# DLRM recommendation tower in raw Bass: embedding lookup by one-hot matmul and by indirect gather, pairwise interactions on the PE array, and a three-layer MLP, software-pipelined over four chunks with hand-placed semaphores

A Trainium2 kernel in raw Bass, reviewed for correctness before it was run.

## The reference

~~~python
import numpy as np
import jax
import jax.numpy as jnp
def _softmax(x, axis=-1):
    return jax.nn.softmax(x, axis=axis)
def _gelu(x):
    return jax.nn.gelu(x, approximate=True)
def _silu(x):
    return jax.nn.silu(x)
def _sigmoid(x):
    return jax.nn.sigmoid(x)
def _layernorm(x, axis=-1, eps=1e-05):
    m = jnp.mean(x, axis=axis, keepdims=True)
    v = jnp.var(x, axis=axis, keepdims=True)
    return (x - m) / jnp.sqrt(v + eps)
def _scatter_add(tgt, idx, src, axis=0):
    return tgt.at[idx].add(src)
def _segment_sum(src, seg, n):
    return jax.ops.segment_sum(src, seg, n)
kernel_name = 'mk_dlrm_tower_d1_rec_r8_ae7144'
def setup_inputs(seed: int=0):
    np.random.seed(seed)
    _w = jnp.asarray
    def _rec_inputs():
        import jax
        import jax.numpy as jnp
        _tk = jax.random.key(seed)
        ids = jnp.stack([jax.random.randint(jax.random.fold_in(_tk, 200 + f), (2048,), 0, v, jnp.int32) for f, v in enumerate([1250, 1250, 1000, 125000, 12500, 1000, 1250, 1250, 12500, 1250, 1000, 1250, 1000, 1000, 1000, 1000, 1250, 1250, 12500, 1000, 1250, 12500, 1250, 1000, 12500, 1000])], axis=1)
        tbl_0 = 0.05 * jax.random.normal(jax.random.fold_in(_tk, 500 + 0), (1250, 128), jnp.float32)
        tbl_1 = 0.05 * jax.random.normal(jax.random.fold_in(_tk, 500 + 1), (1250, 128), jnp.float32)
        tbl_2 = 0.05 * jax.random.normal(jax.random.fold_in(_tk, 500 + 2), (1000, 128), jnp.float32)
        tbl_3 = 0.05 * jax.random.normal(jax.random.fold_in(_tk, 500 + 3), (125000, 128), jnp.float32)
        tbl_4 = 0.05 * jax.random.normal(jax.random.fold_in(_tk, 500 + 4), (12500, 128), jnp.float32)
        tbl_5 = 0.05 * jax.random.normal(jax.random.fold_in(_tk, 500 + 5), (1000, 128), jnp.float32)
        tbl_6 = 0.05 * jax.random.normal(jax.random.fold_in(_tk, 500 + 6), (1250, 128), jnp.float32)
        tbl_7 = 0.05 * jax.random.normal(jax.random.fold_in(_tk, 500 + 7), (1250, 128), jnp.float32)
        tbl_8 = 0.05 * jax.random.normal(jax.random.fold_in(_tk, 500 + 8), (12500, 128), jnp.float32)
        tbl_9 = 0.05 * jax.random.normal(jax.random.fold_in(_tk, 500 + 9), (1250, 128), jnp.float32)
        tbl_10 = 0.05 * jax.random.normal(jax.random.fold_in(_tk, 500 + 10), (1000, 128), jnp.float32)
        tbl_11 = 0.05 * jax.random.normal(jax.random.fold_in(_tk, 500 + 11), (1250, 128), jnp.float32)
        tbl_12 = 0.05 * jax.random.normal(jax.random.fold_in(_tk, 500 + 12), (1000, 128), jnp.float32)
        tbl_13 = 0.05 * jax.random.normal(jax.random.fold_in(_tk, 500 + 13), (1000, 128), jnp.float32)
        tbl_14 = 0.05 * jax.random.normal(jax.random.fold_in(_tk, 500 + 14), (1000, 128), jnp.float32)
        tbl_15 = 0.05 * jax.random.normal(jax.random.fold_in(_tk, 500 + 15), (1000, 128), jnp.float32)
        tbl_16 = 0.05 * jax.random.normal(jax.random.fold_in(_tk, 500 + 16), (1250, 128), jnp.float32)
        tbl_17 = 0.05 * jax.random.normal(jax.random.fold_in(_tk, 500 + 17), (1250, 128), jnp.float32)
        tbl_18 = 0.05 * jax.random.normal(jax.random.fold_in(_tk, 500 + 18), (12500, 128), jnp.float32)
        tbl_19 = 0.05 * jax.random.normal(jax.random.fold_in(_tk, 500 + 19), (1000, 128), jnp.float32)
        tbl_20 = 0.05 * jax.random.normal(jax.random.fold_in(_tk, 500 + 20), (1250, 128), jnp.float32)
        tbl_21 = 0.05 * jax.random.normal(jax.random.fold_in(_tk, 500 + 21), (12500, 128), jnp.float32)
        tbl_22 = 0.05 * jax.random.normal(jax.random.fold_in(_tk, 500 + 22), (1250, 128), jnp.float32)
        tbl_23 = 0.05 * jax.random.normal(jax.random.fold_in(_tk, 500 + 23), (1000, 128), jnp.float32)
        tbl_24 = 0.05 * jax.random.normal(jax.random.fold_in(_tk, 500 + 24), (12500, 128), jnp.float32)
        tbl_25 = 0.05 * jax.random.normal(jax.random.fold_in(_tk, 500 + 25), (1000, 128), jnp.float32)
        _rk = jax.random.fold_in(_tk, 7)
        r_dense_features = -0.000292821 + 1.00034 * jax.random.normal(jax.random.fold_in(_rk, 101), (2048, 128), jnp.float32)
        W_top1 = 0.0405887 * jax.random.normal(jax.random.fold_in(_tk, 801), (607, 512), jnp.float32)
        W_top2 = 0.0441942 * jax.random.normal(jax.random.fold_in(_tk, 802), (512, 256), jnp.float32)
        W_top3 = 0.0625 * jax.random.normal(jax.random.fold_in(_tk, 803), (256, 1), jnp.float32)
        b_top1 = jnp.zeros((512,), jnp.float32)
        b_top2 = jnp.zeros((256,), jnp.float32)
        return (r_dense_features, ids, tbl_0, tbl_1, tbl_2, tbl_3, tbl_4, tbl_5, tbl_6, tbl_7, tbl_8, tbl_9, tbl_10, tbl_11, tbl_12, tbl_13, tbl_14, tbl_15, tbl_16, tbl_17, tbl_18, tbl_19, tbl_20, tbl_21, tbl_22, tbl_23, tbl_24, tbl_25, W_top1, b_top1, W_top2, b_top2, W_top3)
    r_dense_features, ids, tbl_0, tbl_1, tbl_2, tbl_3, tbl_4, tbl_5, tbl_6, tbl_7, tbl_8, tbl_9, tbl_10, tbl_11, tbl_12, tbl_13, tbl_14, tbl_15, tbl_16, tbl_17, tbl_18, tbl_19, tbl_20, tbl_21, tbl_22, tbl_23, tbl_24, tbl_25, W_top1, b_top1, W_top2, b_top2, W_top3 = _rec_inputs()
    def _L0_rec_setup():
        import jax, jax.numpy as jnp
        import numpy as np
        F = 26
        _TRIU_I, _TRIU_J = np.triu_indices(F + 1, k=1)
        key = jax.random.key(seed)
        k1, k2 = jax.random.split(key)
        B, D = (4096, 128)
        dense_features = jax.random.normal(k1, (B, D), dtype=jnp.float32)
        sparse_features = jax.random.normal(k2, (B, F, D), dtype=jnp.float32)
        return {'dense_features': dense_features, 'sparse_features': sparse_features}
    _L0_rec_all = _L0_rec_setup()
    _L0_rec_in = {k: v for k, v in _L0_rec_all.items() if k in ()}
    del _L0_rec_all
    return {'r_dense_features': r_dense_features, 'ids': ids, 'tbl_0': tbl_0, 'tbl_1': tbl_1, 'tbl_2': tbl_2, 'tbl_3': tbl_3, 'tbl_4': tbl_4, 'tbl_5': tbl_5, 'tbl_6': tbl_6, 'tbl_7': tbl_7, 'tbl_8': tbl_8, 'tbl_9': tbl_9, 'tbl_10': tbl_10, 'tbl_11': tbl_11, 'tbl_12': tbl_12, 'tbl_13': tbl_13, 'tbl_14': tbl_14, 'tbl_15': tbl_15, 'tbl_16': tbl_16, 'tbl_17': tbl_17, 'tbl_18': tbl_18, 'tbl_19': tbl_19, 'tbl_20': tbl_20, 'tbl_21': tbl_21, 'tbl_22': tbl_22, 'tbl_23': tbl_23, 'tbl_24': tbl_24, 'tbl_25': tbl_25, 'W_top1': W_top1, 'b_top1': b_top1, 'W_top2': W_top2, 'b_top2': b_top2, 'W_top3': W_top3}
def reference(r_dense_features, ids, tbl_0, tbl_1, tbl_2, tbl_3, tbl_4, tbl_5, tbl_6, tbl_7, tbl_8, tbl_9, tbl_10, tbl_11, tbl_12, tbl_13, tbl_14, tbl_15, tbl_16, tbl_17, tbl_18, tbl_19, tbl_20, tbl_21, tbl_22, tbl_23, tbl_24, tbl_25, W_top1, b_top1, W_top2, b_top2, W_top3):
    import jax
    import jax.numpy as jnp
    def _L0_rec_ref(dense_features, sparse_features):
        import jax, jax.numpy as jnp
        import numpy as np
        F = 26
        _TRIU_I, _TRIU_J = np.triu_indices(F + 1, k=1)
        combined = jnp.concatenate([dense_features[:, None, :], sparse_features], axis=1)
        interactions = jnp.einsum('bfd,bgd->bfg', combined, combined)
        interactions_flat = interactions[:, _TRIU_I, _TRIU_J]
        return jnp.concatenate([dense_features, interactions_flat], axis=1)
    e = jnp.stack([tbl_0[ids[:, 0]], tbl_1[ids[:, 1]], tbl_2[ids[:, 2]], tbl_3[ids[:, 3]], tbl_4[ids[:, 4]], tbl_5[ids[:, 5]], tbl_6[ids[:, 6]], tbl_7[ids[:, 7]], tbl_8[ids[:, 8]], tbl_9[ids[:, 9]], tbl_10[ids[:, 10]], tbl_11[ids[:, 11]], tbl_12[ids[:, 12]], tbl_13[ids[:, 13]], tbl_14[ids[:, 14]], tbl_15[ids[:, 15]], tbl_16[ids[:, 16]], tbl_17[ids[:, 17]], tbl_18[ids[:, 18]], tbl_19[ids[:, 19]], tbl_20[ids[:, 20]], tbl_21[ids[:, 21]], tbl_22[ids[:, 22]], tbl_23[ids[:, 23]], tbl_24[ids[:, 24]], tbl_25[ids[:, 25]]], axis=1)
    z = _L0_rec_ref(r_dense_features, e)
    z = z.reshape(z.shape[0], -1)
    h = jnp.concatenate([z, r_dense_features], axis=1)
    h = jnp.maximum(h @ W_top1 + b_top1, 0.0)
    h = jnp.maximum(h @ W_top2 + b_top2, 0.0)
    y = h @ W_top3
    return y
_drawn_inputs = setup_inputs
def setup_inputs(seed=0):
    import zlib
    import numpy as np
    out = dict(_drawn_inputs(seed))
    spreads = {'b_top1': (0.0, 0.1), 'b_top2': (0.0, 0.1)}
    factors = {}
    for name, (base, spread) in spreads.items():
        noise = np.random.default_rng([zlib.crc32(name.encode()), seed]).standard_normal(out[name].shape)
        drawn = base * np.exp(spread * noise) if base else spread * noise
        out[name] = jnp.asarray(drawn.astype(out[name].dtype))
    for name, factor in factors.items():
        out[name] = (out[name] * factor).astype(out[name].dtype)
    return out
~~~

## The kernel

A first version; none has passed the check yet.

The kernel computes the whole tower in one launch, 512 samples per chunk. Seven 1000-row tables stay in SBUF as a float32r high and low part and are read by one-hot matmuls; the other nineteen are gathered row by row with indirect DMA. Four samples share each Gram matmul, and their diagonal blocks are copied out by ScalarE and VectorE in separate PSUM quadrants, transposed and packed into the 351 pairs. The three-layer MLP follows, with the two copies of the dense features folded into one weight block.

~~~python
from contextlib import ExitStack
import concourse.bass as bass
from concourse import mybir
F32 = mybir.dt.float32
F32R = mybir.dt.float32r
I32 = mybir.dt.int32
U32 = mybir.dt.uint32
ALU = mybir.AluOpType
ACT = mybir.ActivationFunctionType
P = 128
LOOKUP_TABLES = [2, 5, 10, 12, 13, 14, 15]
def build(nc, aps, out):
    ids = aps["ids"]
    B, NTAB = ids.shape
    D = aps["r_dense_features"].shape[1]
    assert D == P
    F = NTAB + 1
    H1 = aps["W_top1"].shape[1]
    H2 = aps["W_top2"].shape[1]
    PAIRS = F * (F - 1) // 2
    TILE = P
    HALF = 2 * TILE
    CHUNK = 2 * HALF
    NCHUNK = B // CHUNK
    NTILE = B // TILE
    NL = len(LOOKUP_TABLES)
    GATHER_TABLES = [f for f in range(NTAB) if f not in LOOKUP_TABLES]
    NG = len(GATHER_TABLES)
    ROWS_PER_PART = aps[f"tbl_{LOOKUP_TABLES[0]}"].shape[0] // 125
    VP = 125
    KT = ROWS_PER_PART
    assert all(aps[f"tbl_{f}"].shape[0] == VP * KT for f in LOOKUP_TABLES)
    QUAD = 4
    QW = 32
    NA = F - 1
    GROUPS_STEP = 8
    STEPS = HALF // QUAD // GROUPS_STEP
    PER_BANK = 4
    K_PAIR = [(k, min(P, PAIRS - k)) for k in range(0, PAIRS, P)]
    T_BANKS = 8
    A_OF = [range(NA * b // T_BANKS, NA * (b + 1) // T_BANKS) for b in range(T_BANKS)]
    PAIR0 = [F * a - a * (a + 1) // 2 for a in range(F)]
    FEAT = [0] + [f + 1 for f in GATHER_TABLES]
    XGROUPS = [list(range(g, min(g + 4, len(FEAT)))) for g in range(1, len(FEAT), 4)]
    USES_X = 1 + len(XGROUPS)
    USES_MLP = T_BANKS + len(K_PAIR) + H1 // P + H2 // P + 1
    USES_HALF = 2 * USES_X + NL
    USES = 2 * USES_HALF + USES_MLP
    BASE = NTILE // 4 + NL
    assert USES % 2 == 0 and NL <= STEPS and B % CHUNK == 0
    def x_done(c, t):
        h, q = divmod(t, 2)
        between = 0 if q == 0 or (h == 1 and isinstance(c, int) and c == NCHUNK - 1) else min(NL, STEPS // 2)
        return c * USES + BASE + h * USES_HALF + USES_X * (q + 1) + between
    def lookup_done(c, h, m):
        return c * USES + BASE + h * USES_HALF + USES_X * (1 if m < STEPS // 2 else 2) + m + 1
    def runs(slots):
        i = 0
        while i < len(slots):
            n = 1
            while i + n < len(slots) and slots[i + n] - slots[i + n - 1] == slots[min(i + 1, len(slots) - 1)] - slots[i]:
                n += 1
            yield i, slots[i], (slots[i + 1] - slots[i] if n > 1 else 1), n
            i += n
    with ExitStack() as ctx:
        def sb(name, shape, dt=F32):
            return ctx.enter_context(nc.sbuf_tensor(name, shape, dt))
        def sem(name):
            return ctx.enter_context(nc.semaphore(name))
        ident = sb("ident", [P, P])
        ident_r = sb("ident_r", [P, P], F32R)
        ids_t = sb("ids_t", [NTAB, B], F32R)
        ids_tile = sb("ids_tile", [P, 4, NTAB], I32)
        vrow_i = sb("vrow_i", [VP, KT], I32)
        vrow = sb("vrow", [VP, KT])
        table_hi = sb("table_hi", [VP, NL, KT, D], F32R)
        table_lo = sb("table_lo", [VP, NL, KT, D], F32R)
        onehot = sb("onehot", [VP, 2, KT, HALF], F32R)
        rows = sb("rows", [P, 2, 1 + NG, D])
        XT = [sb(f"xt{h}", [D, HALF, QW]) for h in range(2)]
        A = sb("A", [P, NA, P])
        pairs_or_h1 = sb("pairs_or_h1", [P, max(QUAD * PAIRS, H1 // P * CHUNK)])
        pairs_t_or_h2 = sb("pairs_t_or_h2", [P, max(len(K_PAIR), H2 // P) * CHUNK])
        dense_t = sb("dense_t", [D, CHUNK])
        w1_dense = sb("w1_dense", [D, H1])
        w1_pair = sb("w1_pair", [P, len(K_PAIR), H1])
        w2 = sb("w2", [P, H1 // P, H2])
        w3 = sb("w3", [P, H2 // P])
        b1 = sb("b1", [P, H1 // P])
        b2 = sb("b2", [P, H2 // P])
        pairs = pairs_or_h1[:, 0:QUAD * PAIRS].rearrange("p (j x) -> p j x", j=QUAD)
        h1 = pairs_or_h1[:, 0:H1 // P * CHUNK].rearrange("p (n s) -> p n s", s=CHUNK)
        pairs_t = pairs_t_or_h2[:, 0:len(K_PAIR) * CHUNK].rearrange("p (k s) -> p k s", s=CHUNK)
        h2 = pairs_t_or_h2[:, 0:H2 // P * CHUNK].rearrange("p (n s) -> p n s", s=CHUNK)
        y_row = pairs_t_or_h2[0:1, H2 // P * CHUNK:(H2 // P + 1) * CHUNK]
        raw = A[:].rearrange("p a s -> p (a s)")[0:VP, 0:2 * KT * D].rearrange("p (u k d) -> p u k d", u=2, k=KT)
        spare = A[:].rearrange("p a s -> p (a s)")[:, 2 * KT * D:]
        ids_all = dense_t[:, 0:NTILE * NTAB].bitcast(I32).rearrange("p (t f) -> p t f", f=NTAB)
        w1_again = spare[:, 0:H1]
        ids_f = spare[:, H1:H1 + NTILE * NTAB].rearrange("p (t f) -> p t f", f=NTAB)
        ring = ctx.enter_context(nc.psum_tensor("ring", [P, 2, 512], F32))
        idb = ctx.enter_context(nc.psum_tensor("idb", [P, 2, 512], F32))
        gram = ctx.enter_context(nc.psum_tensor("gram", [P, 2, 2, 512], F32))
        ids_landed = sem("ids_landed")
        ids_slot = [sem(f"ids_slot{t}") for t in range(4)]
        rows_landed = [sem(f"rows_landed{q}") for q in range(2)]
        dense_landed = [sem(f"dense_landed{q}") for q in range(2)]
        weights_landed = sem("weights_landed")
        raw_landed = [sem(f"raw_landed{u}") for u in range(2)]
        const_ready = sem("const_ready")
        cleared = sem("cleared")
        ids_f_ready = sem("ids_f_ready")
        ident_r_ready = sem("ident_r_ready")
        vrow_ready = sem("vrow_ready")
        hi_ready = sem("hi_ready")
        lo_ready = sem("lo_ready")
        w1_ready = sem("w1_ready")
        filled = sem("filled")
        emptied = sem("emptied")
        idb_ready = sem("idb_ready")
        onehot_ready = sem("onehot_ready")
        gram_ready = sem("gram_ready")
        gram_act = sem("gram_act")
        gram_dve = sem("gram_dve")
        y_stored = sem("y_stored")
        tiles_begun = sem("tiles_begun")
        block = ctx.enter_context(nc.Block())
        def product_views(h, s, j):
            g0 = (h * STEPS + s) * GROUPS_STEP
            dst = A[QW * j:QW * j + F, :, g0:g0 + GROUPS_STEP].rearrange("b a (u g) -> b u g a", g=PER_BANK)
            src = gram[QW * j:QW * j + F, s % 2, :, 0:PER_BANK * QUAD * NA].rearrange(
                "b u (g x) -> b u g x", g=PER_BANK)[:, :, :, NA * j:NA * (j + 1)]
            return dst, src
        @block.sync
        def _(sp):
            def load_ids(c, t):
                src = ids[bass.ds(c * CHUNK + t * TILE, TILE), :]
                sp.dma_start(ids_tile[:, t, :], src).then_inc(ids_slot[t], 16)
            def load_dense(c, t):
                src = aps["r_dense_features"][bass.ds(c * CHUNK + t * TILE, TILE), :]
                sp.dma_start(rows[:, t % 2, 0, :], src).then_inc(dense_landed[t % 2], 16)
            def tiles(c, ts, more_ids=True):
                for dc, t in ts:
                    sp.wait_ge(filled, x_done(c + dc - (1 if t < 2 else 0), (t + 2) % 4))
                    load_dense(c + dc, t)
            for t in range(4):
                load_ids(0, t)
            sp.dma_start(ids_all[:], ids.rearrange("(t p) f -> p t f", p=P)).then_inc(ids_landed, 16)
            load_dense(0, 0)
            load_dense(0, 1)
            sp.wait_ge(cleared, 1)
            for j, f in enumerate(LOOKUP_TABLES):
                if j >= 2:
                    sp.wait_ge(hi_ready, j - 1)
                    sp.wait_ge(lo_ready, j - 1)
                sp.dma_start(raw[:, j % 2], aps[f"tbl_{f}"].rearrange("(p k) d -> p k d", k=KT)).then_inc(raw_landed[j % 2], 16)
            W1, W2 = aps["W_top1"], aps["W_top2"]
            sp.dma_start(w1_dense[:], W1[0:D, :]).then_inc(weights_landed, 16)
            sp.dma_start(w1_again[:], W1[D + PAIRS:2 * D + PAIRS, :]).then_inc(weights_landed, 16)
            for k, (k0, w) in enumerate(K_PAIR):
                sp.dma_start(w1_pair[0:w, k, :], W1[D + k0:D + k0 + w, :]).then_inc(weights_landed, 16)
            sp.dma_start(w2[:], W2.rearrange("(k p) n -> p k n", p=P)).then_inc(weights_landed, 16)
            with nc.allow_non_contiguous_dma(reason="biases and W3: a few hundred single values, once"):
                sp.dma_start(w3[:], aps["W_top3"].rearrange("(k p) o -> p (k o)", p=P)).then_inc(weights_landed, 16)
                sp.dma_start(b1[:], aps["b_top1"].rearrange("(n p) -> p n", p=P)).then_inc(weights_landed, 16)
                sp.dma_start(b2[:], aps["b_top2"].rearrange("(n p) -> p n", p=P)).then_inc(weights_landed, 16)
            def next_ids(c, t):
                sp.wait_ge(rows_landed[t % 2], 16 * NG * (2 * c + t // 2 + 1))
                load_ids(c + 1, t)
            with sp.Fori(0, NCHUNK - 1) as c:
                tiles(c, [(0, 2)])
                next_ids(c, 0)
                tiles(c, [(0, 3)])
                next_ids(c, 1)
                tiles(c, [(1, 0)])
                next_ids(c, 2)
                tiles(c, [(1, 1)])
                next_ids(c, 3)
            tiles(NCHUNK - 1, [(0, 2), (0, 3)])
        @block.gpsimd
        def _(pool):
            def gathers(c, t):
                pool.wait_ge(ids_slot[t], 16 * (c + 1))
                pool.sem_inc(tiles_begun, 1)
                for r, f in enumerate(GATHER_TABLES):
                    pool.indirect_dma_start(
                        rows[:, t % 2, 1 + r, :], None, aps[f"tbl_{f}"],
                        bass.IndirectOffsetOnAxis(ap=ids_tile[:, t, f:f + 1].bitcast(U32), axis=0),
                    ).then_inc(rows_landed[t % 2], 16)
            def gathers_after(c, dc, t):
                pool.wait_ge(filled, x_done(c + dc - (1 if t < 2 else 0), (t + 2) % 4))
                gathers(c + dc, t)
            pool.iota(vrow_i[:], pattern=[[1, KT]], base=0, channel_multiplier=KT).then_inc(const_ready, 1)
            pool.memset(ident[:], 0.0).then_inc(const_ready, 1)
            pool.wait_ge(const_ready, 2)
            pool.affine_select(out=ident[:], in_=ident[:], compare_op=ALU.not_equal, fill=1.0, base=0,
                               pattern=[[-1, P]], channel_multiplier=1).then_inc(const_ready, 1)
            gathers(0, 0)
            gathers(0, 1)
            with pool.Fori(0, NCHUNK - 1) as c:
                gathers_after(c, 0, 2)
                gathers_after(c, 0, 3)
                gathers_after(c, 1, 0)
                gathers_after(c, 1, 1)
            gathers_after(NCHUNK - 1, 0, 2)
            gathers_after(NCHUNK - 1, 0, 3)
        @block.tensor
        def _(pe):
            use = [0]
            def claim(c, base):
                n = use[0]
                use[0] += 1
                if not isinstance(c, int) or c * USES + base + n >= 2:
                    pe.wait_ge(emptied, c * USES + base + n - 1)
                return ring[:, (base + n) % 2, :]
            def spread_ids(M, col):
                i = M % NL
                f = LOOKUP_TABLES[i]
                return pe.matmul(idb[:, M % 2, 0:HALF], ident_r[0:NTAB, f:f + 1].to_broadcast([NTAB, P]),
                                 ids_t[:, col], start=True, stop=True)
            def lookup(c, base, m, bank, ready):
                ps = claim(c, base)
                pe.wait_ge(onehot_ready, ready)
                for k in range(KT):
                    for part in (table_hi, table_lo):
                        last = pe.matmul(ps[:, 0:HALF], part[:, m, k, :], onehot[:, bank, k, :],
                                         start=(k == 0 and part is table_hi), stop=(k == KT - 1 and part is table_lo))
                last.then_inc(filled, 1)
            def transpose_rows(c, t):
                q = t % 2
                pe.wait_ge(dense_landed[q], 16 * (2 * c + t // 2 + 1))
                pe.wait_ge(rows_landed[q], 16 * NG * (2 * c + t // 2 + 1))
                for group in [[0]] + XGROUPS:
                    ps = claim(c, BASE)
                    for i, r in enumerate(group):
                        last = pe.transpose(ps[:, i * P:(i + 1) * P], rows[:, q, r, :], ident[:])
                    last.then_inc(filled, 1)
            def products(c, h, s):
                n = 2 * STEPS * c + STEPS * h + s
                if s % (STEPS // 2) == 0:
                    pe.wait_ge(emptied, x_done(c, 2 * h + s // (STEPS // 2)))
                if h == 1 or s >= 2:
                    pe.wait_ge(gram_act, n - 1)
                    pe.wait_ge(gram_dve, n - 1)
                for g in range(GROUPS_STEP):
                    s0 = (s * GROUPS_STEP + g) * QUAD
                    four = XT[h][:, s0:s0 + QUAD, :].rearrange("d j f -> d (j f)")
                    cols = XT[h][:, s0:s0 + QUAD, 0:NA]
                    col = (g % PER_BANK) * QUAD * NA
                    last = pe.matmul(gram[:, s % 2, g // PER_BANK, col:col + QUAD * NA], four, cols,
                                     start=True, stop=True)
                last.then_inc(gram_ready, 1)
            def half(c, h, lookups, last_half=False):
                for s in range(STEPS):
                    if s % (STEPS // 2) == 0:
                        transpose_rows(c, 2 * h + s // (STEPS // 2))
                    products(c, h, s)
                    if lookups and s < NL:
                        M = (h + 1) * NL + s
                        nxt = M + 1
                        if not (last_half and s == NL - 1):
                            col = (c * CHUNK + HALF * (nxt // NL))
                            spread_ids(nxt, bass.ds(col, HALF)).then_inc(idb_ready, 1)
                        lookup(c, BASE, s, M % 2, 2 * NL * c + M + 1)
            def mlp(c):
                pe.wait_ge(gram_act, 2 * STEPS * (c + 1))
                pe.wait_ge(gram_dve, 2 * STEPS * (c + 1))
                for span in A_OF:
                    ps = claim(c, BASE)
                    for i, a in enumerate(span):
                        last = pe.transpose(ps[:, i * P:(i + 1) * P], A[:, a, :], ident[:])
                    last.then_inc(filled, 1)
                pe.wait_ge(emptied, c * USES + BASE + use[0])
                for k, (k0, w) in enumerate(K_PAIR):
                    ps = claim(c, BASE)
                    for j in range(QUAD):
                        last = pe.transpose(ps[0:w, j * P:(j + 1) * P], pairs[:, j, k0:k0 + w], ident[:])
                    last.then_inc(filled, 1)
                pe.wait_ge(w1_ready, 1)
                pe.wait_ge(weights_landed, 16 * N_WEIGHTS)
                pe.wait_ge(emptied, c * USES + BASE + use[0])
                for n in range(H1 // P):
                    ps = claim(c, BASE)
                    cols = slice(n * P, (n + 1) * P)
                    pe.matmul(ps[:], w1_dense[:, cols], dense_t[:], start=True, stop=False)
                    for k, (k0, w) in enumerate(K_PAIR):
                        last = pe.matmul(ps[:], w1_pair[0:w, k, cols], pairs_t[0:w, k, :], start=False,
                                         stop=(k == len(K_PAIR) - 1))
                    last.then_inc(filled, 1)
                pe.wait_ge(emptied, c * USES + BASE + use[0])
                for n in range(H2 // P):
                    ps = claim(c, BASE)
                    for k in range(H1 // P):
                        last = pe.matmul(ps[:], w2[:, k, n * P:(n + 1) * P], h1[:, k, :], start=(k == 0),
                                         stop=(k == H1 // P - 1))
                    last.then_inc(filled, 1)
                pe.wait_ge(emptied, c * USES + BASE + use[0])
                ps = claim(c, BASE)
                for k in range(H2 // P):
                    last = pe.matmul(ps[0:1, :], w3[:, k:k + 1], h2[:, k, :], start=(k == 0), stop=(k == H2 // P - 1))
                last.then_inc(filled, 1)
            pe.wait_ge(const_ready, 3)
            pe.wait_ge(ids_f_ready, 1)
            for t in range(0, NTILE, 4):
                ps = claim(0, 0)
                for i in range(4):
                    last = pe.transpose(ps[0:NTAB, i * P:(i + 1) * P], ids_f[:, t + i, :], ident[:])
                last.then_inc(filled, 1)
            pe.wait_ge(emptied, NTILE // 4)
            pe.wait_ge(ident_r_ready, 1)
            spread_ids(0, slice(0, HALF)).then_inc(idb_ready, 1)
            for m in range(NL):
                nxt = m + 1
                spread_ids(nxt, slice(HALF * (nxt // NL), HALF * (nxt // NL) + HALF)).then_inc(idb_ready, 1)
                pe.wait_ge(hi_ready, m + 1)
                pe.wait_ge(lo_ready, m + 1)
                lookup(0, 0, m, m % 2, m + 1)
            pe.wait_ge(cleared, 3)
            with pe.Fori(0, NCHUNK - 1) as c:
                use[0] = 0
                half(c, 0, True)
                half(c, 1, True)
                mlp(c)
            use[0] = 0
            half(NCHUNK - 1, 0, True, last_half=True)
            half(NCHUNK - 1, 1, False)
            mlp(NCHUNK - 1)
        @block.scalar
        def _(act):
            use = [0]
            def take(c, base):
                n = use[0]
                use[0] += 1
                act.wait_ge(filled, c * USES + base + n + 1)
                return ring[:, (base + n) % 2, :]
            def store_lookup(c, base, h, m):
                ps = take(c, base)
                act.copy(XT[h][:, :, LOOKUP_TABLES[m] + 1], ps[:, 0:HALF]).then_inc(emptied, 1)
            def store_rows(c, t):
                h, q = divmod(t, 2)
                xt = XT[h][:, q * TILE:(q + 1) * TILE, :]
                ps = take(c, BASE)
                act.copy(xt[:, :, 0], ps[:, 0:P])
                g = TILE // QUAD
                act.copy(dense_t[:].rearrange("d (j i) -> d j i", j=QUAD)[:, :, t * g:(t + 1) * g],
                         ps[:, 0:P].rearrange("d (i j) -> d j i", j=QUAD)).then_inc(emptied, 1)
                for group in XGROUPS:
                    ps = take(c, BASE)
                    for i, f0, step, n in runs([FEAT[r] for r in group]):
                        last = act.copy(xt[:, :, f0:f0 + step * (n - 1) + 1:step].rearrange("d s f -> d f s"),
                                        ps[:, i * P:(i + n) * P].rearrange("d (f s) -> d f s", f=n))
                    last.then_inc(emptied, 1)
            def half(c, h, lookups):
                for s in range(STEPS):
                    if s % (STEPS // 2) == 0:
                        store_rows(c, 2 * h + s // (STEPS // 2))
                    act.wait_ge(gram_ready, 2 * STEPS * c + STEPS * h + s + 1)
                    last = act.copy(*product_views(h, s, 2))
                    last = act.copy(*product_views(h, s, 3))
                    last.then_inc(gram_act, 1)
                    if lookups and s < NL:
                        store_lookup(c, BASE, 1 - h, s)
            def mlp(c):
                for span in A_OF:
                    ps = take(c, BASE)
                    for i, a in enumerate(span):
                        n = NA - a
                        blk = ps[:, i * P:(i + 1) * P].rearrange("p (j b) -> p j b", j=QUAD)
                        last = act.copy(pairs[:, :, PAIR0[a]:PAIR0[a] + n], blk[:, :, a + 1:F])
                    last.then_inc(emptied, 1)
                act.wait_ge(y_stored, 16 * c)
                for k, (k0, w) in enumerate(K_PAIR):
                    ps = take(c, BASE)
                    act.copy(pairs_t[0:w, k, :], ps[0:w, :]).then_inc(emptied, 1)
                act.wait_ge(weights_landed, 16 * N_WEIGHTS)
                for n in range(H1 // P):
                    ps = take(c, BASE)
                    act.activation(h1[:, n, :], ps[:], ACT.Relu, bias=b1[:, n:n + 1]).then_inc(emptied, 1)
                for n in range(H2 // P):
                    ps = take(c, BASE)
                    act.activation(h2[:, n, :], ps[:], ACT.Relu, bias=b2[:, n:n + 1]).then_inc(emptied, 1)
                ps = take(c, BASE)
                act.copy(y_row[0:1, :].rearrange("o (i j) -> o j i", j=QUAD),
                         ps[0:1, :].rearrange("o (j i) -> o j i", j=QUAD)).then_inc(emptied, 1)
                act.wait_ge(emptied, c * USES + BASE + use[0])
                act.dma_start(out[bass.ds(c * CHUNK, CHUNK), :].rearrange("s o -> o s"), y_row[0:1, :]).then_inc(y_stored, 16)
            for t in range(0, NTILE, 4):
                ps = take(0, 0)
                act.copy(ids_t[:, t * P:(t + 4) * P], ps[0:NTAB, :]).then_inc(emptied, 1)
            for m in range(NL):
                act.wait_ge(raw_landed[m % 2], 16 * (m // 2 + 1))
                act.copy(table_hi[:, m], raw[:, m % 2]).then_inc(hi_ready, 1)
                if m >= 1:
                    store_lookup(0, 0, 0, m - 1)
            store_lookup(0, 0, 0, NL - 1)
            act.wait_ge(w1_ready, 1)
            act.wait_ge(lo_ready, NL)
            act.wait_ge(hi_ready, NL)
            with act.Fori(0, NCHUNK - 1) as c:
                use[0] = 0
                half(c, 0, True)
                half(c, 1, True)
                mlp(c)
            use[0] = 0
            half(NCHUNK - 1, 0, True)
            half(NCHUNK - 1, 1, False)
            mlp(NCHUNK - 1)
            act.wait_ge(y_stored, 16 * NCHUNK)
        @block.vector
        def _(dve):
            def one_hot(M, ready, free):
                dve.wait_ge(idb_ready, ready)
                if free is not None:
                    dve.wait_ge(filled, free)
                dve.tensor_tensor(onehot[:, M % 2], idb[0:VP, M % 2, 0:HALF].unsqueeze(1).to_broadcast([VP, KT, HALF]),
                                  vrow[:].unsqueeze(2).to_broadcast([VP, KT, HALF]), ALU.is_equal).then_inc(onehot_ready, 1)
            dve.memset(A[:], 0.0).then_inc(cleared, 1)
            for h in range(2):
                dve.memset(XT[h][:, :, F:QW], 0.0).then_inc(cleared, 1)
            dve.wait_ge(ids_landed, 16)
            dve.wait_ge(cleared, 1)
            dve.tensor_copy(ids_f[:], ids_all[:]).then_inc(ids_f_ready, 1)
            dve.wait_ge(const_ready, 3)
            dve.tensor_copy(ident_r[:], ident[:]).then_inc(ident_r_ready, 1)
            dve.tensor_copy(vrow[:], vrow_i[:]).then_inc(vrow_ready, 1)
            dve.wait_ge(vrow_ready, 1)
            for m in range(NL):
                dve.wait_ge(hi_ready, m + 1)
                dve.tensor_tensor(table_lo[:, m], raw[:, m % 2], table_hi[:, m].bitcast(F32), ALU.subtract).then_inc(lo_ready, 1)
                one_hot(m, m + 1, NTILE // 4 + m - 1 if m >= 2 else None)
            one_hot(NL, NL + 1, NTILE // 4 + NL - 1)
            dve.wait_ge(weights_landed, 16 * N_WEIGHTS)
            dve.tensor_tensor(w1_dense[:], w1_dense[:], w1_again[:], ALU.add).then_inc(w1_ready, 1)
            def half(c, h, lookups, last_half=False):
                for s in range(STEPS):
                    dve.wait_ge(gram_ready, 2 * STEPS * c + STEPS * h + s + 1)
                    dve.tensor_copy(*product_views(h, s, 0))
                    dve.tensor_copy(*product_views(h, s, 1)).then_inc(gram_dve, 1)
                    if lookups and s < NL and not (last_half and s == NL - 1):
                        M = (h + 1) * NL + s + 1
                        if s >= 1:
                            free = lookup_done(c, h, s - 1)
                        else:
                            free = c * USES + BASE + (USES_HALF if h else 0)
                        one_hot(M, 2 * NL * c + M + 1, free)
            dve.wait_ge(w1_ready, 1)
            dve.wait_ge(lo_ready, NL)
            dve.wait_ge(hi_ready, NL)
            with dve.Fori(0, NCHUNK - 1) as c:
                half(c, 0, True)
                half(c, 1, True)
            half(NCHUNK - 1, 0, True, last_half=True)
            half(NCHUNK - 1, 1, False)
N_WEIGHTS = 9
_OUTS = [((2048, 1), 'float32')]
_INS = (["r_dense_features", "ids"] + [f"tbl_{i}" for i in range(26)]
        + ["W_top1", "b_top1", "W_top2", "b_top2", "W_top3"])
def kernel(**inputs):
    import numpy as np
    import concourse.bacc as bacc
    from concourse import mybir as mb
    from concourse.bass_utils import run_bass_kernel_spmd
    nc = bacc.Bacc("TRN2", target_bir_lowering=False, num_devices=1)
    arrays, aps = {}, {}
    for name in _INS:
        a = np.ascontiguousarray(inputs[name])
        arrays[f"in_{name}"] = a
        aps[name] = nc.dram_tensor(f"in_{name}", a.shape, mb.dt.from_np(a.dtype), kind="ExternalInput").ap()
    shape, dtype = _OUTS[0]
    out = nc.dram_tensor("out_y", shape, mb.dt.from_np(np.dtype(dtype)), kind="ExternalOutput").ap()
    build(nc, aps, out)
    r = run_bass_kernel_spmd(nc, [arrays], core_ids=[0])
    return r.results[0]["out_y"]
~~~

## The check

The check is the build for the chip, then a run in the instruction-level simulator with its race detector on. The run must end, and the outputs must be finite and agree with the reference within bounds. The ways it can end:

A. it passes
B. a data race: two accesses to the same memory (SBUF, PSUM or DRAM) that nothing orders, a PSUM bank conflict among them
C. a semaphore race: a wait that different increments can meet, or an increment or clear that is not ordered with a wait and can change what the wait sees
D. deadlock or hang: instructions wait on each other for ever, whether the build finds the cycle, the simulator stops, or the run times out
E. NaN or inf turns up in an output or on the way
F. wrong values: finite, but they differ from the reference by more than the check allows
G. a read of memory that was never written or still holds another tile's data, or an access out of bounds
H. the build refuses the kernel: no space, an operand or instruction that the hardware rules do not allow, or a check of the builder such as low-precision accumulation
I. the chip stops the program with an error

## The review, before the run

**Constants.** F=27, NL=7, NG=19, STEPS=8, USES_X=6, USES_HALF=19, USES_MLP=18, USES=56, BASE=11. SBUF adds up to about 206.5 KiB per partition. The Trainium skill's SBUF page gives about 208 KiB usable, so it fits with about 1.5 KiB spare. `ring`, `idb` and `gram` take 2+2+4 PSUM banks, all eight.

**Ring.** Use g waits `emptied >= g-1`, so use g-2 has been read. ScalarE waits `filled >= g+1`. Both engines take uses in the same order: four id transposes, seven lookups (11 = BASE), then 6 + 4 lookups + 6 + 3 lookups per half, then 18. USES is even, so bank parity survives each trip. The last chunk has 49 uses, and both sides count with `use[0]`.

**`x_done`.** For q=0 the offset is 6. For q=1 it is 16, or 12 in the last half, which has no lookups. `x_done(3, 3)` = 168+11+19+12 = 210, which matches the count. The loop forms called by SP and Pool only name chunks 0 to 2, so `between` = 4 is right there.

**One-hot.** Vector M uses `onehot` bank M%2 and waits for lookup M-2. `lookup_done(c,h,4)` gives offset 17 = 6+4+6+1. At s=0, `free` covers the whole previous half. `idb` bank M+1 is rewritten only after `lookup` M-1 waited on `onehot_ready`. The last spread has absolute index 55, and `last_half` skips the same step on PE and DVE.

**Gram.** Step n waits `gram_act` and `gram_dve >= n-1`. The skipped waits at h=0, s<2 are covered by `mlp`, which waits for all 16 steps. ScalarE reads quadrants 2 and 3 while VectorE reads 0 and 1 of the same banks. The Trainium skill's PSUM page says different quadrants of one bank do not collide.

**`rows` and `ids_tile`.** Dense loads and gathers wait for the previous tile's transposes. `next_ids` waits `16 * NG * (2 * c + t // 2 + 1)`. The next gathers on that semaphore start only after PE saw the full count, so no partial sum can satisfy it. `tiles_begun` is never waited on and is harmless.

**Shared SBUF.**
- `raw`, `w1_again` and `ids_f` lie in `A`. ScalarE and VectorE wait `w1_ready`, `lo_ready` and `hi_ready` before writing products.
- `raw` slot reuse waits `hi_ready` and `lo_ready >= j-1`.
- `ids_all` in `dense_t` is consumed before ScalarE's first tile store, through `ids_f_ready` and `filled`.
- `pairs`/`h1` and `pairs_t`/`h2` are separated by PE's `emptied` waits and ScalarE's `filled` waits.
- `y_row` overlaps `pairs_t` k=2. `act.wait_ge(y_stored, 16 * c)` covers that.

**XT.** Lookups write `XT[1-h]` after PE's last products on that half. Columns 27 to 31 are zeroed and PE waits `cleared >= 3`. Twenty gathered or dense features plus seven lookups fill all 27 slots. `runs` on [12,17,18,19] gives a stride-5 pair and then 18,19, which is correct.

**Uninitialised reads.** `A` is cleared. Later bytes on partitions 27 to 31 of each quadrant are finite and never selected. Every transposed column that is read has been written.

**Layout.** `A[32j+b, a, i]` is sample 4i+j. `PAIR0` follows triu order. `dense_t`, `pairs_t` and the final `y_row` rearrange use the same (j i) order. W1 rows 0:128 and 479:607 are added. Nine DMAs match `N_WEIGHTS`.

**Progress.** SP's table loads depend only on ACT and DVE, which depend on PE lookups, not on the weights. No cycle was found.

**Numerics.** Lookup ids are below 1000, so the spread should be exact if float32r keeps at least ten bits. Hi plus lo should recover nearly all of fp32.

**Least trusted.** Builder acceptance comes first: the zero-step float32r stationary `ident_r[0:NTAB, f:f+1].to_broadcast([NTAB, P])`, the 3-D moving operand against a flat output in `products`, and `"(k p) o -> p (k o)"` on `W_top3`. Next is a PSUM conflict rule drawn by bank rather than by quadrant.

A 0.63, B 0.10, C 0.03, D 0.05, E 0.02, F 0.04, G 0.02, H 0.10, I 0.01

Forecast: A

## The result

The version passed the check.

## Why

Only one run is known: this version passed. No run with a wait or a part left out is shown, so the following is from the code. Each slip named below was not run.

**Ring counts.** With F=27, NL=7 and STEPS=8, a loop trip makes 56 uses after 11 in the prologue. `pe.wait_ge(emptied, c * USES + base + n - 1)` lets PE write a bank only when the use two before it has been read. `assert USES % 2 == 0` matters because the bank is `(base + n) % 2` without `c`. With an odd count, the last use of one trip and the first of the next would share a bank. The wait would still allow one unread use, so PE could write where ScalarE reads.

**XT before the products.** `pe.wait_ge(emptied, x_done(c, 2 * h + s // (STEPS // 2)))` stands at 27 for tile 1 of chunk 0: 11 prologue uses, 6 row uses, 4 lookups and 6 row uses. Without `between` it would be 23. The ring claims only force 25, so the last two groups of columns could still be in flight.

The last half has no lookups, and `c == NCHUNK - 1` drops the 4. `x_done(3, 3)` is then 210, exactly what has been issued. Asking for 214 would make PE wait for uses that PE itself issues later, and the run would hang.

**Gram banks.** Step n reuses the banks of step n-2, and `pe.wait_ge(gram_act, n - 1)` with its `gram_dve` twin covers both readers. The first two steps of a chunk skip the waits, but `mlp` has already waited for `2 * STEPS * (c + 1)`. VectorE takes `product_views(h, s, 0)` and `1`, ScalarE takes `2` and `3`, so the two share banks but no quadrant, in PSUM or in `A`. The detector accepted this.

**One-hot and `idb`.** The spread for M+1 follows `lookup` M-1 in PE's program. That lookup waited on `onehot_ready`, so vector M-1 has been built from the `idb` bank before the spread overwrites it.

The same program order protects `onehot`. The Trainium skill's TensorE page says matmuls start and finish in program order, so `idb_ready` for M already means that lookup M-2 is done. The `free` waits in `one_hot` repeat this. Whether the detector would accept the kernel without them is not run.

**Memory used twice.**
- `raw`, `w1_again` and `ids_f` lie inside `A`. ScalarE and VectorE wait on `w1_ready`, `lo_ready` and `hi_ready` before the first product copy.
- `y_row` is the third slice of `pairs_t_or_h2`. `act.wait_ge(y_stored, 16 * c)` holds the next chunk's `pairs_t` copies until the store has landed. Without it, nothing orders that DMA read against the copy.
- `rows_landed[q]` serves two tiles per chunk. Gathers for the next tile in a slot wait for a `filled` value that PE reaches only after seeing the earlier full count. Increments of two tiles therefore never mix below a threshold.

**Numbers.** `PAIR0` follows the upper-triangle order. The (j i) sample order is the same in `dense_t`, `pairs_t` and the last layer's PSUM row, and the final copy into `y_row` undoes it. The table is split as `table_hi` plus `raw - table_hi`, and a one-hot sum adds only zeros to the chosen row.

**Not settled.** The pass does not show the error margin, how float32r rounds, or which waits are needed. It does show that the builder took the zero-step float32r stationary operand and the strided `W_top3` load.

## On a chip

A simulator pass leaves open how the chip rounds float32r in the one-hot lookups and the id spread; nothing shown settles that. ScalarE and VectorE reading different quadrants of one `gram` bank rests on the PSUM page cited in the review, which reports such pairs running clean on trn2. The timing of the DMAs and of the five engines was not tried on a chip.

## The review in hindsight

The forecast was right. What decided it was working the counts out with numbers. The review reached 210 for `x_done(3, 3)` and 49 uses in the last chunk, two of the places where the shorter final half could have left a wait that no increment meets. It also paired each aliased buffer with the wait that separates its two lives.

Its least trusted places were builder acceptance and a PSUM rule drawn by bank. Both were fair to doubt, since no line of the kernel could close them; the run did.

One statement was right but can be added to, and one was loose. For `onehot` it named the wait on lookup M-2 through `lookup_done`, which the code does make. PE's program order already gives that through `idb_ready`, because the spread for M is issued after lookup M-2. A value of `lookup_done` that was too low would therefore not have left the buffer unprotected.

"Dense loads and gathers wait for the previous tile's transposes" should name the tile that last held the same `rows` slot, two tiles earlier, as `(t + 2) % 4` shows.

## What to carry to other kernels

When a loop is peeled and its last trip does less work, recount every threshold that spans the missing part: one too high can hang, one too low can race. When a bank index leaves out the loop variable, check that the uses per trip divide evenly by the number of banks. Where one region serves as scratch and then as working storage, name for each pair of lives the wait that ends the first, DMA reads included.
